# A change to a kernel

A Trainium2 kernel in raw Bass. Each change is traced through the code before it is run; then its result is given, and at the end why.

## The inputs

The reference program's inputs, by name, type and shape:

~~~text
x: float32 [8, 1024, 512]
cond_1024: float32 [8, 512]
L0_cond_base_layer: float32 [512, 512]
L0_cond_w1: float32 [512, 512]
L0_cond_b1: float32 [512]
L0_cond_w2: float32 [512, 8192]
L0_cond_b2: float32 [8192]
L0_cond_ln_g: float32 [512]
L0_cond_ln_b: float32 [512]
L1_cond_weight: float32 [512, 512]
~~~

## The kernel

This version passes the check below. Parts that the changes do not touch are left out, as marked.

~~~python
from contextlib import ExitStack
import concourse.bass as bass
from concourse import mybir
ALU = mybir.AluOpType
ACT = mybir.ActivationFunctionType
F32 = mybir.dt.float32
F32R = mybir.dt.float32r
P = 128
B = 8
T = 1024
D = 512
RANK = 8
KC = D // P
HALVES = 2
TH = T // HALVES
UNITS = 16
STORED = 5
BANKS = 4
RTMP = 2
LN_EPS = 1e-5
D_EPS = 1e-8
YS_SCALE = float(D) ** -0.5
STREAMS = 5
PAIRS = 4
RAW = 6
X_RING = 4
Q_RING = 8
FAST = (1, 3, 5, 7)
STEPS = (("a11", "b11", 0, True), ("a12", "b21", 2, True), ("s2", "t2", 0, False), ("s3", "t3", 2, True),
         ("s1", "t1", 0, False), ("s4", "b22", 0, False), ("a22", "t4", 2, False))
X_QUARTER = {"b11": (0, 0), "b21": (0, 1), "b12": (1, 0), "b22": (1, 1)}
X_LAST = {(0, 0): "t1", (0, 1): "t4", (1, 0): "t3", (1, 1): "b22"}
X_HOME = {"b11": (0, 0), "b21": (0, 1), "b22": (1, 1), "t1": (0, 0), "t3": (1, 0), "t4": (0, 1), "t2": "sum"}
Q_HOME = {"a11": (0, 0), "a12": (0, 1), "a22": (1, 1), "s2": (0, 0), "s3": (1, 0), "s4": (0, 1), "s1": "sum"}
ORDER = (1, 2, 3, 4, 0, 5, 6, 7)
W2_AFTER = {(1, 0): 3, (1, 2): 3, (2, 0): 3, (2, 2): 3, (3, 0): 4}
def cond_residual_kernel(nc, xT, condp, w0T, w0n, w1n, wm, w2u, b2q, out):
    ctx = ExitStack()
    with ctx:
        def sb(name, shape, dt=F32):
            return ctx.enter_context(nc.sbuf_tensor(name, shape, dt))
        def sem(name):
            return ctx.enter_context(nc.semaphore(name))
        base = sb("base", [P, STORED, KC, D])
        w0s = sb("w0s", [P, 2, KC, D], F32R)
        qs = sb("qs", [P, Q_RING, 2, D], F32R)
# ... lines 47 to 55 left out
        ysb = sb("ysb", [P, KC, 64])
        dib = sb("dib", [P, KC, 64])
        ones = sb("ones", [P, P])
        ident = sb("ident", [P, P])
        eye4 = sb("eye4", [P, 4, 4])
        q_sum = sb("q_sum", [P, 2, 2 * P])
        mask = sb("mask", [P, 2, 4])
        cond_prm = sb("cond_prm", [P, KC * B + 3 * KC])
        ys = sb("ys", [P, B, KC])
        dts = sb("dts", [P, B, KC])
        dinv = sb("dinv", [P, B, KC])
        lns = sb("lns", [P, 16, KC * B])
        cond = cond_prm[:, 0:KC * B].rearrange("p (k b) -> p k b", k=KC)
        prm = cond_prm[:, KC * B:].rearrange("p (i k) -> p i k", i=3)
        wms, w1sq, w0raw = base[:, 2], base[:, 3], base[:, 4]
        ysq, ae = [base[:, 1, 2, i * P:(i + 1) * P].rearrange("p (k c) -> p k c", k=KC) for i in range(2)]
        d2_rows, h_rows = base[:, 1, 2, 2 * P:3 * P], base[:, 1, 2, 3 * P:4 * P]
        b2s = base[0:16, 1, 3, :]
        hz = base[:, 3, 0, :].rearrange("p (u k r b) -> p u k r b", u=4, k=KC, r=4)
        d_spread = base[:, 3, 3, :].rearrange("p (k n) -> p k n", k=KC)
        w0nat = base[:, 4]
        asp, csp = qs[:, 4, 0], qs[:, 4, 1]
        perm = qs[:, 5, 0].rearrange("p (o m) -> p o m", o=4)
        sel3 = ysb[:, 0:2].rearrange("p k (q b) -> p (k q) b", b=4)
        sel2 = dib[0:16, 0:2].rearrange("p k c -> p (k c)")
        pairs = stream[:, 0:2].rearrange("p s (q o) n -> p (s q) o n", q=2)
        raw = [xr[:, 0], xr[:, 1], stream[:, 2, 0:2], stream[:, 2, 2:4], stream[:, 3, 0:2], stream[:, 3, 2:4]]
        streams = [stream[:, i] for i in range(4)] + [xr[:].rearrange("p c k n -> p (c k) n")]
        ab, ct, c_part = stream[:, 0, 0], stream[0:64, 0, 1], stream[0:64, 0, 2]
        tiles = [ctx.enter_context(nc.psum_tensor(f"tile{i}", [P, D], F32)) for i in range(BANKS)]
        acc2 = ctx.enter_context(nc.psum_tensor("acc2", [P, D], F32))
        spare = ctx.enter_context(nc.psum_tensor("spare", [P, D], F32))
        aux = [ctx.enter_context(nc.psum_tensor(f"aux{i}", [P, D], F32)) for i in range(2)]
        ranks = [aux[0], aux[1], acc2, spare]
        cond_loaded = sem("cond_loaded")
        w1_loaded = [sem(f"w1_loaded{i}") for i in range(KC)]
        w0_loaded = [sem(f"w0_loaded{i}") for i in range(KC)]
        w0n_loaded = sem("w0n_loaded")
        wm_loaded = sem("wm_loaded")
        b2_loaded = sem("b2_loaded")
        w2_loaded = [sem(f"w2_loaded{i}") for i in range(STREAMS)]
        x_loaded = [sem(f"x_loaded{i}") for i in range(RAW)]
        stored = [sem(f"stored{i}") for i in range(PAIRS)]
        consts_ready = sem("consts_ready")
        pool_step = sem("pool_step")
        mask_ready = sem("mask_ready")
        ys_ready = sem("ys_ready")
# ... lines 103 to 124 left out
        hz_ready = sem("hz_ready")
        acc2_steps = sem("acc2_steps")
        r_used = sem("r_used")
        r_scaled = sem("r_scaled")
        r_eyed = sem("r_eyed")
        r_hi = sem("r_hi")
        r_lo = sem("r_lo")
        tile_done = sem("tile_done")
        bank_free = sem("bank_free")
# ... lines 134 to 136 left out
        late_kept = sem("late_kept")
        ab_ready = sem("ab_ready")
        a_hi = sem("a_hi")
        a_lo = sem("a_lo")
# ... lines 141 to 157 left out
        EARLY = STORED * KC
# ... lines 159 to 200 left out
        def x_raw(b, home):
            return raw[raw_no[b, home] % RAW]
        def x_slot(b, x):
            return xs[:, x_op[b, x] % X_RING]
        def q_slot(b, q):
            return qs[:, q_op[b, q] % Q_RING]
        def q_raw(b, home):
            if home == "sum":
                return q_sum[:]
            i, j = home
            return base[:, (b - 1) % STORED, 2 * j:2 * j + 2, 2 * P * i:2 * P * i + 2 * P]
        def late_fast(b):
            return KC * len([f for f in FAST if STORED <= f <= b])
        def keep(b, cc):
            return (b - 1) * KC + cc + 1
        def rs_free(engine, b, kc):
            if b == 0:
                return
            if b > STORED:
                engine.wait_ge(r_used, 3 * b)
            elif kc < KC - 1:
                engine.wait_ge(r_used, 3 * (b - 1) + kc + 1)
            else:
                engine.wait_ge(tile_done, b * KC)
        block = ctx.enter_context(nc.Block())
        @block.sync
        def _(sp):
            def load_w2(unit):
                at = unit % STREAMS
                if unit >= STREAMS:
                    sp.wait_ge(acc2_steps, 1 + unit - STREAMS + 1)
                sp.dma_start(streams[at], w2u[unit]).then_inc(w2_loaded[at], 16)
            def load_x(b, h, cp):
                r = raw_no[b, (h, cp)]
                if r >= RAW:
                    sp.wait_ge(x_lo, raw_used[r - RAW])
                else:
                    sp.wait_ge(acc2_steps, 1 + UNITS - 1)
                sp.dma_start(raw[r % RAW], xT[b, h, cp]).then_inc(x_loaded[r % RAW], 16)
            sp.dma_start(cond_prm[:], condp).then_inc(cond_loaded, 16)
            sp.dma_start(w1s[:, 0], w1n[:, 0]).then_inc(w1_loaded[0], 16)
            sp.dma_start(w1s[:, 1], w1n[:, 1]).then_inc(w1_loaded[1], 16)
            sp.dma_start(w0raw[:, 1], w0T[:, 1]).then_inc(w0_loaded[1], 16)
            for kc in range(2, KC):
                sp.dma_start(w1s[:, kc], w1n[:, kc]).then_inc(w1_loaded[kc], 16)
            for kc in range(2, KC):
                sp.dma_start(w0raw[:, kc], w0T[:, kc]).then_inc(w0_loaded[kc], 16)
            sp.dma_start(wms, wm).then_inc(wm_loaded, 16)
            sp.dma_start(b2s, b2q).then_inc(b2_loaded, 16)
            for unit in range(UNITS):
                load_w2(unit)
            sp.wait_ge(w0_lo, KC)
            sp.dma_start(w0nat, w0n).then_inc(w0n_loaded, 16)
            def store_block(b, name, slot):
                h, oh = int(name[2]) - 1, int(name[1]) - 1
                sp.wait_ge(block_out, dve_no[b, name, 1])
                sp.dma_start(out[b, h, oh], pairs[:, slot]).then_inc(stored[slot], 16)
            for b in range(B):
                load_x(b, 0, 0)
                if b - 1 in FAST:
                    store_block(b - 1, "c11", 0)
                load_x(b, 0, 1)
                if b - 2 in FAST:
                    store_block(b - 2, "c21", 1)
# ... lines 265 to 270 left out
            if B - 1 in FAST:
                store_block(B - 1, "c11", 0)
                store_block(B - 1, "c22", 2)
                for m in range(2):
                    sp.wait_ge(block_out, dve_no[B - 1, "c21", m])
                    sp.dma_start(out[B - 1, 0, 1, :, m:m + 1], pairs[:, 1, m:m + 1]).then_inc(stored[1], 16)
            for i in range(PAIRS):
                sp.wait_ge(stored[i], 16 * (B + (i == (1 if B - 1 in FAST else PAIRS - 1))))
        @block.gpsimd
        def _(pool):
            nc.gpsimd.memset(ones[:], 1.0).then_inc(pool_step, 1)
            nc.gpsimd.memset(base[:, 1, 2, 0:2 * P], 0.0).then_inc(pool_step, 1)
            nc.gpsimd.memset(sel3, 0.0).then_inc(pool_step, 1)
            nc.gpsimd.memset(eye4[:], 0.0).then_inc(pool_step, 1)
            pool.wait_ge(pool_step, 4)
            nc.gpsimd.affine_select(out=ident[:], in_=ones[:], compare_op=ALU.is_equal, fill=0.0, base=0,
                                    pattern=[[-1, P]], channel_multiplier=1).then_inc(consts_ready, 1)
            nc.gpsimd.affine_select(out=sel3, in_=sel3, compare_op=ALU.not_equal, fill=1.0, base=0,
                                    pattern=[[-4, 32], [-1, 4]], channel_multiplier=1).then_inc(consts_ready, 1)
            nc.gpsimd.affine_select(out=eye4[:], in_=eye4[:], compare_op=ALU.not_equal, fill=1.0, base=0,
                                    pattern=[[-1, 4], [1, 4]], channel_multiplier=0).then_inc(consts_ready, 1)
            nc.gpsimd.affine_select(out=sel2, in_=ones[0:16, :], compare_op=ALU.is_ge, fill=0.0, base=0,
                                    pattern=[[1, P]], channel_multiplier=-8).then_inc(pool_step, 1)
            pool.wait_ge(pool_step, 5)
            nc.gpsimd.affine_select(out=sel2, in_=sel2, compare_op=ALU.is_ge, fill=0.0, base=7,
                                    pattern=[[-1, P]], channel_multiplier=8).then_inc(consts_ready, 1)
            pool.wait_ge(consts_ready, 4)
            for c in range(2):
                for g in range(2):
                    for q in range(2):
                        src = ident[:, q * 64:(q + 1) * 64].rearrange("p (r b) -> p r b", b=B)[:, :, 4 * g:4 * g + 4]
                        dst = perm[:, 2 * c + g].rearrange("p (u v r b) -> p u v r b", u=2, v=2, b=4)
                        for i in range(2):
                            at = dst[:, q, i] if c else dst[:, i, q]
                            nc.gpsimd.tensor_copy(at, src).then_inc(perm_ready, 1)
            pool.wait_ge(mask_ready, 1)
            for b in range(B):
                if b < 4:
                    pool.wait_ge(squared, 1)
                else:
                    pool.wait_ge(squared, 2)
                if b == 2:
                    pool.wait_ge(tile_done, EARLY)
                elif b > 2:
                    pool.wait_ge(ac_done, keep(b - 2, KC - 1))
                nc.gpsimd.tensor_scalar(amk[:, b % 2], asq[:, b // 4].bitcast(F32), mask[:, 0, b % 4:b % 4 + 1], None,
                                        ALU.mult).then_inc(amk_ready, 1)
        @block.scalar
        def _(act):
            nc.scalar.dma_start(w0raw[:, 0], w0T[:, 0]).then_inc(w0_loaded[0], 16)
            act.wait_ge(pool_step, 1)
            nc.scalar.activation(lns[:, 15, 0:1], ones[:, 0:1], ACT.Sqrt)
            def w0_high(kc):
                act.wait_ge(w0_eyed, kc + 1)
                nc.scalar.copy(w0s[:, 0, kc], w0raw[:, kc]).then_inc(w0_hi, 1)
            def r_high(b, kc):
                act.wait_ge(r_eyed, b * KC + kc + 1)
                rs_free(act, b, kc)
                nc.scalar.copy(rs[:, kc, 0], rtmp[:, kc % RTMP]).then_inc(r_hi, 1)
            def evacuate_base(b, chunks=range(KC)):
                for cc in chunks:
                    act.wait_ge(tile_done, b * KC + cc + 1)
                    nc.scalar.copy(base[:, b, cc, :], tiles[cc][:]).then_inc(bank_free, 1)
            def w1_square(kc):
                act.wait_ge(w1_loaded[kc], 16)
                nc.scalar.activation(w1sq[:, kc], w1s[:, kc], ACT.Square).then_inc(w1sq_ready, 1)
# ... lines 337 to 353 left out
            nc.scalar.activation(lns[:, 4], lns[:, 3], ACT.Sqrt).then_inc(d_root, 1)
            nc.scalar.activation(lns[:, 15, 0:1], ones[:, 0:1], ACT.Gelu)
            act.wait_ge(h_done, 1)
            nc.scalar.copy(h_rows, aux[1][:, P:2 * P]).then_inc(h_copied, 1)
# ... lines 358 to 372 left out
            def x_high(b, x):
                home = X_HOME[x] if b in FAST else x
                if b in FAST and x[0] == "t":
                    act.wait_ge(x_stepped, 4 * FAST.index(b) + {"t1": 1, "t3": 2, "t2": 3, "t4": 4}[x])
                else:
                    act.wait_ge(x_loaded[raw_no[b, home] % RAW], 16 * raw_loads[b, home])
                if x_op[b, x] >= X_RING:
                    act.wait_ge(tile_done, x_used[x_op[b, x] - X_RING])
                nc.scalar.copy(x_slot(b, x)[:, 0], x_raw(b, home)).then_inc(x_hi, 1)
            def squared_rows(to, g, bank, n):
                act.wait_ge(perm_done, n)
                nc.scalar.copy(to[:, g], bank[:]).then_inc(squared, 1)
            def q_high(b, q):
# ... lines 386 to 407 left out
                nc.scalar.copy(to, src).then_inc(p_hi, 1)
            act.wait_ge(ab_ready, 1)
            act.wait_ge(perm_ready, 16)
            nc.scalar.copy(asp[0:64, :], ab[64:128, :]).then_inc(a_hi, 1)
            nc.scalar.copy(asp[64:128, :], ab[64:128, :]).then_inc(a_hi, 1)
            evacuate_base(3)
            r_high(4, 3)
# ... lines 415 to 426 left out
            def evacuate_out(b, h, o):
                slot = 2 * h + o // 2
                act.wait_ge(tile_done, tile_no[b, h, o])
                if o % 2 == 0 and b > 0:
                    act.wait_ge(stored[slot], 16 * b)
                nc.scalar.activation(pairs[:, slot, o % 2], tiles[o][:], ACT.Copy,
                                     scale=dts[:, b, o:o + 1]).then_inc(bank_free, 1)
                alone = (b, slot) == (B - 1, PAIRS - 1)
                if o % 2 == 1 or alone:
                    part = slice(o % 2, o % 2 + 1) if alone else slice(0, 2)
                    act.wait_ge(bank_free, act_no[b, h, o])
                    nc.scalar.dma_start(out[b, h, o // 2, :, part], pairs[:, slot, part]).then_inc(stored[slot], 16)
            def evacuate_block(b, name, j, slot, oh):
                for m in range(2):
                    act.wait_ge(tile_done, tile_no[b, j, m])
                    if m == 0:
                        act.wait_ge(stored[slot], 16 * b)
                    o = 2 * oh + m
                    nc.scalar.activation(pairs[:, slot, m], tiles[m][:], ACT.Copy,
                                         scale=dts[:, b, o:o + 1]).then_inc(bank_free, 1)
            def plain_batch(b):
# ... lines 448 to 462 left out
                if n in FAST:
                    if late:
                        x_high(n, "b11")
                        x_high(n, "b21")
                        for cc in range(KC):
                            act.wait_ge(ac_done, keep(n, cc))
                            nc.scalar.copy(base[:, (n - 1) % STORED, cc], ranks[cc][:]).then_inc(late_kept, 1)
                    q_high(n, "a11")
                    q_high(n, "a12")
# ... lines 472 to 530 left out
        def _(dve):
            small = [0]
            def step(instruction):
                small[0] += 1
                instruction.then_inc(ln_step, 1)
                dve.wait_ge(ln_step, small[0])
            turn = [0]
            def d_next(instruction):
                turn[0] += 1
                instruction.then_inc(d_step, 1)
                dve.wait_ge(d_step, turn[0])
            def row(i, n=KC * B):
                return lns[:, i, 0:n]
            def by_chunk(i):
                return lns[:, i].rearrange("p (k b) -> p k b", k=KC)
            def turned(i):
                return aux[0][:, i * P:(i + 1) * P].rearrange("p (k c) -> p k c", k=KC)[:, :, 0:B]
            def over_chunks(i):
                return lns[:, i, 0:B].rearrange("p (k b) -> p k b", k=1).to_broadcast([P, KC, B])
            def over_partitions(i):
                return row(i, B).rearrange("p (b o) -> p b o", o=1)
            dve.wait_ge(cond_loaded, 16)
            step(nc.vector.tensor_reduce(over_partitions(14), cond.rearrange("p k b -> p b k"),
                                         mybir.AxisListType.X, ALU.add))
            nc.vector.tensor_scalar(ys[:].rearrange("p b k -> p k b"), cond, YS_SCALE, None,
                                    ALU.mult).then_inc(ys_ready, 1)
            dve.wait_ge(ys_ready, 1)
            dve.wait_ge(pool_step, 2)
            nc.vector.tensor_tensor(ysq[:, :, 0:B], ys[:].rearrange("p b k -> p k b"),
                                    ys[:].rearrange("p b k -> p k b"), ALU.mult).then_inc(ysq_ready, 1)
# ... lines 561 to 566 left out
            nc.vector.tensor_reduce(over_partitions(13), row(5).rearrange("p (k b) -> p b k", k=KC),
                                    mybir.AxisListType.X, ALU.add).then_inc(sum_done, 1)
            def add_two(kc):
                dve.wait_ge(w0_loaded[kc], 16)
                blk = w0raw[:, kc, kc * P:(kc + 1) * P]
                nc.vector.scalar_tensor_tensor(blk, ident[:], 2.0, blk, ALU.mult, ALU.add).then_inc(w0_eyed, 1)
            def w0_low(kc):
                dve.wait_ge(w0_hi, kc + 1)
                nc.vector.tensor_tensor(w0s[:, 1, kc], w0raw[:, kc], w0s[:, 0, kc].bitcast(F32),
                                        ALU.subtract).then_inc(w0_lo, 1)
            def r_scale(b, kc):
                n = b * KC + kc
                slot = rtmp[:, kc % RTMP]
                if n >= RTMP:
                    dve.wait_ge(r_lo, n + 1 - RTMP)
                scaled = nc.vector.tensor_scalar(slot, w1s[:, kc], ys[:, ORDER[b], kc:kc + 1], None, ALU.mult)
                if b == 0:
# ... lines 584 to 588 left out
                nc.vector.scalar_tensor_tensor(blk, ident[:], dinv[:, ORDER[b], kc:kc + 1], blk, ALU.mult,
                                               ALU.add).then_inc(r_eyed, 1)
            def r_low(b, kc):
                dve.wait_ge(r_hi, b * KC + kc + 1)
                nc.vector.tensor_tensor(rs[:, kc, 1], rtmp[:, kc % RTMP], rs[:, kc, 0].bitcast(F32),
                                        ALU.subtract).then_inc(r_lo, 1)
            def r_build(b):
                r_scale(b, 0)
                r_scale(b, 1)
                r_low(b, 0)
                r_scale(b, 2)
                r_low(b, 1)
                r_scale(b, 3)
                r_low(b, 2)
                r_low(b, 3)
            dve.wait_ge(consts_ready, 1)
            add_two(0)
            dve.wait_ge(w1_loaded[0], 16)
            r_scale(0, 0)
            dve.wait_ge(sum_done, 3)
            step(nc.vector.tensor_scalar(row(2, B), aux[0][:, 64:64 + B], 1.0 / D, LN_EPS, ALU.mult, ALU.add))
            w0_low(0)
            r_low(0, 0)
# ... lines 612 to 617 left out
            step(nc.vector.tensor_tensor(row(7, B), row(6, B), row(5, B), ALU.mult))
            step(nc.vector.scalar_tensor_tensor(row(0, B), row(7, B), 1.5, row(5, B), ALU.add, ALU.mult))
            w0_low(1)
            r_low(0, 1)
# ... lines 622 to 624 left out
            step(nc.vector.tensor_tensor(by_chunk(8), by_chunk(1), over_chunks(0), ALU.mult))
            step(nc.vector.tensor_tensor(by_chunk(9), by_chunk(8), prm[:, 1].to_broadcast([P, KC, B]), ALU.mult))
            nc.vector.tensor_tensor(ae[:, :, 0:B], by_chunk(9), prm[:, 2].to_broadcast([P, KC, B]),
                                    ALU.add).then_inc(ae_ready, 1)
            w0_low(2)
            r_low(0, 2)
# ... lines 631 to 635 left out
            dve.wait_ge(d2_turned, 1)
            d_next(nc.vector.tensor_scalar(by_chunk(3), turned(1), D_EPS, None, ALU.add))
            dve.wait_ge(d_root, 1)
            d_next(nc.vector.reciprocal(row(6), row(4)))
            d_next(nc.vector.scalar_tensor_tensor(row(7), row(6), -0.5, row(3), ALU.mult, ALU.mult))
            d_next(nc.vector.tensor_tensor(row(8), row(7), row(6), ALU.mult))
            d_next(nc.vector.scalar_tensor_tensor(dts[:].rearrange("p b k -> p k b"), by_chunk(8), 1.5, by_chunk(6),
                                                  ALU.add, ALU.mult))
            d_next(nc.vector.tensor_tensor(dinv[:].rearrange("p b k -> p k b"),
                                           dts[:].rearrange("p b k -> p k b"), by_chunk(3), ALU.mult))
            r_scale(1, 0)
            r_scale(1, 1)
            r_low(1, 0)
            r_scale(1, 2)
            r_low(1, 1)
            dve.wait_ge(h_turned, 1)
            nc.vector.tensor_tensor(by_chunk(11), turned(2), prm[:, 0].to_broadcast([P, KC, B]),
                                    ALU.add).then_inc(z_ready, 1)
            dve.wait_ge(h_ready, 1)
            dve.wait_ge(consts_ready, 4)
            for u in range(4):
                nc.vector.tensor_tensor(hz[:, u], lns[:, 15].rearrange("p (k o b) -> p k o b", k=KC, o=1)
                                        .to_broadcast([P, KC, 4, B]),
                                        eye4[:, u].rearrange("p (o r c) -> p o r c", o=1, c=1)
                                        .to_broadcast([P, KC, 4, B]), ALU.mult).then_inc(hz_ready, 1)
            r_scale(1, 3)
            r_low(1, 2)
            r_low(1, 3)
            for kc in range(KC):
                nc.vector.tensor_scalar(d_spread[:, kc], ident[:], dinv[:, ORDER[0], kc:kc + 1], None,
                                        ALU.mult).then_inc(spread_ready, 1)
            nc.vector.tensor_reduce(mask[:, 0], sel3.rearrange("p q b -> p b q"), mybir.AxisListType.X,
                                    ALU.add).then_inc(mask_ready, 1)
            r_build(2)
            r_build(3)
# ... lines 671 to 676 left out
            def fix_first(cc):
                dve.wait_ge(w0n_loaded, 16)
                blk = w0nat[:, cc, cc * P:(cc + 1) * P]
                nc.vector.scalar_tensor_tensor(blk, ident[:], 2.0, blk, ALU.mult, ALU.add).then_inc(first_fixed, 1)
                dve.wait_ge(first_fixed, 3 * cc + 1)
                dve.wait_ge(spread_done, 1)
                nc.vector.tensor_tensor(w0nat[:, cc], spare[:], w0nat[:, cc], ALU.mult).then_inc(first_fixed, 1)
                dve.wait_ge(first_fixed, 3 * cc + 2)
                dve.wait_ge(bank_free, cc + 1)
                nc.vector.tensor_tensor(base[:, 0, cc], base[:, 0, cc], w0nat[:, cc], ALU.add).then_inc(first_fixed, 1)
            def x_low(b, x):
                home = X_HOME[x] if b in FAST else x
                dve.wait_ge(x_hi, x_op[b, x] + 1)
                nc.vector.tensor_tensor(x_slot(b, x)[:, 1], x_raw(b, home), x_slot(b, x)[:, 0].bitcast(F32),
                                        ALU.subtract).then_inc(x_lo, 1)
            def x_sums(b):
                n = 4 * FAST.index(b)
                b11, b21, b12, b22, t2 = [x_raw(b, k) for k in ((0, 0), (0, 1), (1, 0), (1, 1), "sum")]
                dve.wait_ge(x_loaded[raw_no[b, (1, 0)] % RAW], 16 * raw_loads[b, (1, 0)])
                nc.vector.tensor_tensor(b11, b12, b11, ALU.subtract).then_inc(x_stepped, 1)
                dve.wait_ge(x_loaded[raw_no[b, (1, 1)] % RAW], 16 * raw_loads[b, (1, 1)])
                nc.vector.tensor_tensor(b12, b22, b12, ALU.subtract).then_inc(x_stepped, 1)
                dve.wait_ge(x_stepped, n + 1)
                nc.vector.tensor_tensor(t2, b22, b11, ALU.subtract).then_inc(x_stepped, 1)
                dve.wait_ge(x_stepped, n + 3)
                nc.vector.tensor_tensor(b21, b21, t2, ALU.subtract).then_inc(x_stepped, 1)
            def columns(to, by):
                return nc.vector.tensor_tensor(to[:].rearrange("p k (r b) -> p k r b", b=B),
                                               aux[0][:, 0:KC * 64].rearrange("p (k r b) -> p k r b", k=KC, b=B),
                                               by[:].rearrange("p b (k o) -> p k o b", o=1)
                                               .to_broadcast([P, KC, RANK, B]), ALU.mult)
            dve.wait_ge(acc2_steps, UNITS + 1)
            nc.vector.tensor_copy(ab, acc2[:]).then_inc(ab_ready, 1)
            r_low(4, 2)
            dve.wait_ge(a_hi, 2)
            nc.vector.tensor_tensor(asp[64:128, :], ab[64:128, :], asp[64:128, :].bitcast(F32),
                                    ALU.subtract).then_inc(a_lo, 1)
            dve.wait_ge(bt_done, 1)
            columns(ysb, ys).then_inc(cols_ready, 1)
            columns(dib, dinv).then_inc(cols_ready, 1)
            fix_first(0)
            r_low(4, 3)
            dve.wait_ge(c_halved, 1)
            nc.vector.tensor_tensor(ct, aux[1][0:64, :], c_part, ALU.add).then_inc(c_step, 1)
            dve.wait_ge(c_hi, 1)
            nc.vector.tensor_tensor(csp[64:128, :], ct, csp[0:64, :].bitcast(F32), ALU.subtract).then_inc(c_lo, 1)
            fix_first(1)
            x_low(0, (0, 0))
            x_low(0, (0, 1))
            def p_sum(b, cc):
                if b == ORDER[0]:
                    dve.wait_ge(first_fixed, 3 * cc + 3)
                dve.wait_ge(ac_done, keep(b, cc))
                dve.wait_ge(bank_free, keep(b, cc))
                nc.vector.tensor_tensor(base[:, b - 1, cc, :], ranks[cc][:], base[:, b - 1, cc, :],
                                        ALU.add).then_inc(p_summed, 1)
            def q_low(b, q):
                dve.wait_ge(p_hi, q_op[b, q] + 1)
                to, hi = q_slot(b, q)[:, 1], q_slot(b, q)[:, 0].bitcast(F32)
                if b in FAST:
                    src = q_raw(b, Q_HOME[q])
                    to, hi = [a.rearrange("p (k n) -> p k n", k=2) for a in (to, hi)]
                else:
                    src = tiles[q][:] if b == 0 else base[:, b - 1, q, :] if b < STORED else ranks[q][:]
                nc.vector.tensor_tensor(to, src, hi, ALU.subtract).then_inc(p_lo, 1)
            def fast_operands(b):
# ... lines 743 to 746 left out
                else:
# ... lines 748 to 750 left out
                    dve.wait_ge(late_kept, late_fast(b))
                nc.vector.tensor_tensor(q_sum[:], a21, a22, ALU.add).then_inc(q_stepped, 1)
                nc.vector.tensor_tensor(a21, a11, a21, ALU.subtract).then_inc(q_stepped, 1)
                q_low(b, "a11")
                q_low(b, "a12")
                dve.wait_ge(q_stepped, n + 1)
                nc.vector.tensor_tensor(a11, q_sum[:], a11, ALU.subtract).then_inc(q_stepped, 1)
                dve.wait_ge(q_stepped, n + 3)
                nc.vector.tensor_tensor(a12, a12, a11, ALU.subtract).then_inc(q_stepped, 1)
# ... lines 760 to 765 left out
            def finish_block(b, name, j, part, slot, oh):
                for m in range(2):
                    dve.wait_ge(tile_done, tile_no[b, j, m])
                    dve.wait_ge(bank_free, act_no[b, part, m])
                    to = pairs[:, slot, m]
                    o = 2 * oh + m
                    nc.vector.scalar_tensor_tensor(to, tiles[2 + m][:], dts[:, b, o:o + 1], to, ALU.mult,
                                                   ALU.add).then_inc(block_out, 1)
            for cc in range(KC):
                q_low(0, cc)
# ... lines 776 to 824 left out
            for b in range(B):
                if b in FAST:
                    fast_batch(b)
                else:
                    plain_batch(b)
        @block.tensor
        def _(pe):
            pe.wait_ge(pool_step, 1)
            def warm_up(n):
                for _ in range(n):
                    nc.tensor.matmul(tiles[BANKS - 1][:, 0:P], ones[:], ones[:], start=True, stop=True)
            def narrow(at, small, wide, ready=None):
                for kc in range(KC):
                    if ready:
                        pe.wait_ge(ready, kc + 1)
                    for g in range(KC):
                        last = nc.tensor.matmul(aux[1][32 * g:32 * g + 32, at * P:(at + 1) * P], small[:, kc],
                                                wide[:, kc, g * P:(g + 1) * P], start=kc == 0, stop=kc == KC - 1,
                                                skip_group_check=True)
                return last
            warm_up(6)
            pe.wait_ge(ln_step, 1)
            nc.tensor.matmul(aux[0][:, 0:B], ones[:], lns[:, 14, 0:B], start=True, stop=True).then_inc(sum_done, 1)
            warm_up(3)
            pe.wait_ge(sum_done, 2)
            nc.tensor.matmul(aux[0][:, 64:64 + B], ones[:], lns[:, 13, 0:B], start=True,
                             stop=True).then_inc(sum_done, 1)
            warm_up(4)
            units = [0]
            def w2_unit():
                u = units[0]
                units[0] += 1
                pe.wait_ge(hz_ready, u // 4 + 1)
                pe.wait_ge(w2_loaded[u % STREAMS], 16 * (u // STREAMS + 1))
                for g in range(4):
                    last = nc.tensor.matmul(acc2[32 * g:32 * g + 32, :], hz[:, u // 4, u % 4], streams[u % STREAMS][:, g, :],
                                            start=False, stop=True, skip_group_check=True)
                last.then_inc(acc2_steps, 1)
            def first_base(between):
                for kc in range(KC):
                    for u, v in ((0, 0), (1, 0), (0, 1)):
                        if (u, v) == (0, 0):
                            pe.wait_ge(w0_hi, kc + 1)
                            pe.wait_ge(r_hi, kc + 1)
                        elif v:
                            pe.wait_ge(r_lo, kc + 1)
                        else:
                            pe.wait_ge(w0_lo, kc + 1)
                        for cc in range(KC):
                            last = nc.tensor.matmul(tiles[cc][:], w0s[:, u, kc, cc * P:(cc + 1) * P], rs[:, kc, v],
                                                    start=kc == 0 and (u, v) == (0, 0),
                                                    stop=kc == KC - 1 and (u, v) == (0, 1))
                            if kc == KC - 1 and v:
                                last.then_inc(tile_done, 1)
                        if kc < KC - 1 and v:
                            last.then_inc(r_used, 1)
                        between(kc, u, v)
            def base_tiles(b, between):
                for kc in range(KC):
                    pe.wait_ge(r_lo, b * KC + kc + 1)
                    for cc in range(KC):
                        if kc == 0:
                            pe.wait_ge(bank_free, b * KC + cc + 1 - BANKS)
                        cols = slice(cc * P, (cc + 1) * P)
                        for u, v in ((0, 0), (0, 1), (1, 0)):
                            last = nc.tensor.matmul(tiles[cc][:], w0s[:, u, kc, cols], rs[:, kc, v],
                                                    start=kc == 0 and (u, v) == (0, 0),
                                                    stop=kc == KC - 1 and (u, v) == (1, 0))
# ... lines 893 to 897 left out
            def rank_free(b, cc):
                if b > STORED and b - 1 in FAST:
                    pe.wait_ge(late_kept, late_fast(b - 1) - KC + cc + 1)
                elif b > STORED:
                    pe.wait_ge(p_lo, q_op[b - 1, cc] + 1)
                elif b > 1:
                    pe.wait_ge(p_summed, keep(b - 1, cc))
                elif cc == KC - 1:
                    pe.wait_ge(first_fixed, 3 * KC)
            def rank_tile(b, cc, start=True):
                pe.wait_ge(amk_ready, b + 1)
                return nc.tensor.matmul((ranks[cc] if b else tiles[cc])[:], amk[:, b % 2, cc * P:(cc + 1) * P],
                                        csq[:, b // 4], start=start, stop=True)
            def rank(b, cc):
                rank_free(b, cc)
                rank_tile(b, cc).then_inc(ac_done, 1)
            def late_base(b, cc):
                if cc == 0:
                    pe.wait_ge(r_lo, b * KC + KC)
                rank_free(b, cc)
                cols = slice(cc * P, (cc + 1) * P)
                for kc in range(KC):
                    for u, v in ((0, 0), (0, 1), (1, 0)):
                        last = nc.tensor.matmul(ranks[cc][:], w0s[:, u, kc, cols], rs[:, kc, v],
                                                start=kc == 0 and (u, v) == (0, 0), stop=False)
                if cc == KC - 1:
                    last.then_inc(r_used, 3)
                rank_tile(b, cc, start=False).then_inc(ac_done, 1)
            def permute(bank, which, rows):
                nc.tensor.matmul(bank[:], perm[:, which], rows, start=True, stop=True).then_inc(perm_done, 1)
            def early(kc, u, v):
                if (kc, u, v) == (1, 0, 1):
                    pe.wait_ge(ysq_ready, 1)
                    narrow(0, ysq, w1sq, ready=w1sq_ready).then_inc(d2_done, 1)
                elif (kc, u, v) == (2, 0, 0):
                    pe.wait_ge(d2_copied, 1)
                    pe.wait_ge(consts_ready, 1)
                    nc.tensor.transpose(aux[0][:, P:2 * P], d2_rows, ident[:]).then_inc(d2_turned, 1)
                elif (kc, u, v) == (2, 0, 1):
                    pe.wait_ge(wm_loaded, 16)
                    pe.wait_ge(ae_ready, 1)
                    narrow(1, ae, wms).then_inc(h_done, 1)
                elif (kc, u, v) == (3, 1, 0):
                    pe.wait_ge(h_copied, 1)
                    nc.tensor.transpose(aux[0][:, 2 * P:3 * P], h_rows, ident[:]).then_inc(h_turned, 1)
            def with_w2(b, kc):
                if (b, kc) == (1, 0):
                    pe.wait_ge(b2_loaded, 16)
                    pe.wait_ge(consts_ready, 4)
                    nc.tensor.matmul(acc2[:], sel2, b2s, start=True, stop=True,
                                     skip_group_check=True).then_inc(acc2_steps, 1)
                elif (b, kc) == (1, 1):
                    pe.wait_ge(spread_ready, KC)
                    for c in range(KC):
                        last = nc.tensor.matmul(spare[:, c * P:(c + 1) * P], ones[:], d_spread[:, c], start=True,
                                                stop=True)
                    last.then_inc(spread_done, 1)
                for _ in range(W2_AFTER.get((b, kc), 0)):
                    w2_unit()
                if (b, kc) == (3, 3):
                    pe.wait_ge(ab_ready, 1)
                    for c in range(KC):
                        last = nc.tensor.transpose(aux[0][:, c * 64:(c + 1) * 64], ab[0:64, c * P:(c + 1) * P],
                                                   ident[0:64, 0:64])
                    last.then_inc(bt_done, 1)
            first_base(early)
            for b in range(1, 4):
                base_tiles(b, with_w2)
            def with_chain(kc):
                if kc == 0:
                    pe.wait_ge(cols_ready, 2)
                    for i in range(2):
                        for g in range(2):
                            c = 2 * g + i
                            nc.tensor.matmul(aux[1][64 * g:64 * g + 64, :], ysb[:, c], w1s[:, c], start=i == 0,
                                             stop=False, skip_group_check=True)
                    for i in range(2):
                        for g in range(2):
                            c = 2 * g + i
                            last = nc.tensor.matmul(aux[1][64 * g:64 * g + 64, c * P:(c + 1) * P], dib[:, c],
                                                    ident[:], start=False, stop=True, skip_group_check=True)
                    last.then_inc(c_done, 1)
                    pe.wait_ge(a_lo, 1)
                    permute(acc2, 0, asp)
                    permute(aux[0], 1, asp)
                elif kc == 1:
                    pe.wait_ge(c_lo, 1)
                    pe.wait_ge(squared, 2)
                    permute(acc2, 2, csp)
                    permute(aux[0], 3, csp)
            for kc in range(KC):
                pe.wait_ge(r_lo, 4 * KC + kc + 1)
                if kc == KC - 1:
                    pe.wait_ge(squared, 4)
                for cc in range(KC):
# ... lines 993 to 995 left out
                    for u, v in ((0, 0), (0, 1), (1, 0)):
                        last = nc.tensor.matmul(tiles[cc][:], w0s[:, u, kc, cols], rs[:, kc, v],
                                                start=kc == 0 and (u, v) == (0, 0), stop=False)
                    if kc == KC - 1:
                        rank_tile(0, cc, start=False).then_inc(tile_done, 1)
                    elif cc == KC - 1:
                        last.then_inc(r_used, 1)
                with_chain(kc)
            def bank_ready(b, j, m):
                at = j + m
                if b == 0:
                    pe.wait_ge(p_lo, at + 1)
                elif b - 1 in FAST:
                    pe.wait_ge(*((bank_free, act_no[b - 1, "c12", at]) if at < 2
                                 else (block_out, dve_no[b - 1, "c21", at - 2])))
                else:
                    pe.wait_ge(bank_free, act_no[b - 1, 1, at])
            def plain_batch(b):
                n = b + 1
                for h in range(HALVES):
                    for o in range(KC):
# ... lines 1017 to 1021 left out
                        for cc in range(KC):
# ... lines 1023 to 1026 left out
                            for u, v in ((0, 0), (0, 1), (1, 0)):
                                last = nc.tensor.matmul(tiles[o][:], q_slot(b, cc)[:, u, cols],
                                                        x_slot(b, (h, cc // 2))[:, v, cc % 2],
                                                        start=cc == 0 and (u, v) == (0, 0),
# ... lines 1031 to 1040 left out
            def fast_batch(b):
                n = b + 1
                for j, (q, x, bank, opens) in enumerate(STEPS):
                    pe.wait_ge(x_lo, x_op[b, x] + 1)
                    pe.wait_ge(p_lo, q_op[b, q] + 1)
                    for m in range(2):
# ... lines 1047 to 1052 left out
                        for k in range(2):
                            cols = slice(k * 2 * P + m * P, k * 2 * P + (m + 1) * P)
                            for u, v in ((0, 0), (0, 1), (1, 0)):
                                last = nc.tensor.matmul(tiles[bank + m][:], q_slot(b, q)[:, u, cols],
                                                        x_slot(b, x)[:, v, k],
                                                        start=opens and k == 0 and (u, v) == (0, 0),
                                                        stop=k == 1 and (u, v) == (1, 0), skip_group_check=True)
                        last.then_inc(tile_done, 1)
                    if STORED <= n < B and 1 <= j <= 4:
# ... lines 1062 to 1065 left out
                else:
                    plain_batch(b)
def kernel(**inputs):
    import numpy as np
    import concourse.bacc as bacc
    from concourse.bass_utils import run_bass_kernel_spmd
    def chunked(a):
        return np.ascontiguousarray(a.reshape(KC, P, -1).transpose(1, 0, 2))
    def columns(a):
        return np.ascontiguousarray(a.reshape(KC, P).T)
    a = {k: np.asarray(v) for k, v in inputs.items()}
    x = a["x"].reshape(B, HALVES, TH, 2, 2, P)
    x = np.ascontiguousarray(x.transpose(0, 1, 3, 5, 4, 2))
    w2 = a["L0_cond_w2"].reshape(KC, P, 2, D, 2, 4)[:, :, ::-1]
    w2 = np.ascontiguousarray(w2.transpose(5, 0, 1, 2, 4, 3)).reshape(UNITS, P, 4, D)
    b2 = np.ascontiguousarray(a["L0_cond_b2"].reshape(2, D, RANK)[::-1].transpose(0, 2, 1)).reshape(16, D)
    arrays = {
        "xT": x,
        "condp": np.concatenate([chunked(a["cond_1024"].T).reshape(P, -1)]
                                + [columns(a["L0_cond_" + k]) for k in ("b1", "ln_g", "ln_b")], axis=1),
        "w0T": chunked(a["L0_cond_base_layer"].T),
        "w0n": chunked(a["L0_cond_base_layer"]),
        "w1n": chunked(a["L1_cond_weight"]),
        "wm": chunked(a["L0_cond_w1"]),
        "w2u": w2,
        "b2q": b2,
    }
    nc = bacc.Bacc("TRN2", target_bir_lowering=False, num_devices=1)
    aps = {k: nc.dram_tensor(f"in_{k}", v.shape, F32, kind="ExternalInput").ap() for k, v in arrays.items()}
    out = nc.dram_tensor("out", (B, HALVES, 2, P, 2, TH), F32, kind="ExternalOutput").ap()
    cond_residual_kernel(nc, out=out, **aps)
    r = run_bass_kernel_spmd(nc, [{f"in_{k}": v for k, v in arrays.items()}], core_ids=[0])
    return np.ascontiguousarray(r.results[0]["out"].transpose(0, 1, 5, 2, 4, 3)).reshape(B, T, D)
~~~

## The check

Each version is built for the chip and then run in the instruction-level simulator with its race detector on. The run must end, and the outputs must be finite and agree with the reference within bounds. A version can fail by a data race, a semaphore race, a deadlock, NaN or inf, wrong values, a read of memory that it has not written, or a refusal by the build. The simulator fills memory that was never written with NaN and refuses most reads of bytes that still belong to an earlier tile.

## Change 1, to the kernel above

~~~diff
--- before.py
+++ after.py
@@ -70,14 +70,13 @@
         wms, w1sq, w0raw = base[:, 2], base[:, 3], base[:, 4]
         ysq, ae = [base[:, 1, 2, i * P:(i + 1) * P].rearrange("p (k c) -> p k c", k=KC) for i in range(2)]
         d2_rows, h_rows = base[:, 1, 2, 2 * P:3 * P], base[:, 1, 2, 3 * P:4 * P]
-        b2s = base[0:16, 1, 3, :]
         hz = base[:, 3, 0, :].rearrange("p (u k r b) -> p u k r b", u=4, k=KC, r=4)
         d_spread = base[:, 3, 3, :].rearrange("p (k n) -> p k n", k=KC)
         w0nat = base[:, 4]
         asp, csp = qs[:, 4, 0], qs[:, 4, 1]
         perm = qs[:, 5, 0].rearrange("p (o m) -> p o m", o=4)
+        b2s = q_sum[:].rearrange("p k n -> p (k n)")
         sel3 = ysb[:, 0:2].rearrange("p k (q b) -> p (k q) b", b=4)
-        sel2 = dib[0:16, 0:2].rearrange("p k c -> p (k c)")
         pairs = stream[:, 0:2].rearrange("p s (q o) n -> p (s q) o n", q=2)
         raw = [xr[:, 0], xr[:, 1], stream[:, 2, 0:2], stream[:, 2, 2:4], stream[:, 3, 0:2], stream[:, 3, 2:4]]
         streams = [stream[:, i] for i in range(4)] + [xr[:].rearrange("p c k n -> p (c k) n")]
@@ -228,14 +227,14 @@
             def load_w2(unit):
                 at = unit % STREAMS
                 if unit >= STREAMS:
-                    sp.wait_ge(acc2_steps, 1 + unit - STREAMS + 1)
+                    sp.wait_ge(acc2_steps, unit - STREAMS + 1)
                 sp.dma_start(streams[at], w2u[unit]).then_inc(w2_loaded[at], 16)
             def load_x(b, h, cp):
                 r = raw_no[b, (h, cp)]
                 if r >= RAW:
                     sp.wait_ge(x_lo, raw_used[r - RAW])
                 else:
-                    sp.wait_ge(acc2_steps, 1 + UNITS - 1)
+                    sp.wait_ge(acc2_steps, UNITS - 1)
                 sp.dma_start(raw[r % RAW], xT[b, h, cp]).then_inc(x_loaded[r % RAW], 16)
             sp.dma_start(cond_prm[:], condp).then_inc(cond_loaded, 16)
             sp.dma_start(w1s[:, 0], w1n[:, 0]).then_inc(w1_loaded[0], 16)
@@ -246,7 +245,8 @@
             for kc in range(2, KC):
                 sp.dma_start(w0raw[:, kc], w0T[:, kc]).then_inc(w0_loaded[kc], 16)
             sp.dma_start(wms, wm).then_inc(wm_loaded, 16)
-            sp.dma_start(b2s, b2q).then_inc(b2_loaded, 16)
+            sp.dma_start(q_sum[:].rearrange("(k b) h n -> k b (h n)", b=B),
+                         b2q.rearrange("k (o n) -> k o n", o=1).to_broadcast([16, B, D])).then_inc(b2_loaded, 16)
             for unit in range(UNITS):
                 load_w2(unit)
             sp.wait_ge(w0_lo, KC)
@@ -289,12 +289,7 @@
                                     pattern=[[-4, 32], [-1, 4]], channel_multiplier=1).then_inc(consts_ready, 1)
             nc.gpsimd.affine_select(out=eye4[:], in_=eye4[:], compare_op=ALU.not_equal, fill=1.0, base=0,
                                     pattern=[[-1, 4], [1, 4]], channel_multiplier=0).then_inc(consts_ready, 1)
-            nc.gpsimd.affine_select(out=sel2, in_=ones[0:16, :], compare_op=ALU.is_ge, fill=0.0, base=0,
-                                    pattern=[[1, P]], channel_multiplier=-8).then_inc(pool_step, 1)
-            pool.wait_ge(pool_step, 5)
-            nc.gpsimd.affine_select(out=sel2, in_=sel2, compare_op=ALU.is_ge, fill=0.0, base=7,
-                                    pattern=[[-1, P]], channel_multiplier=8).then_inc(consts_ready, 1)
-            pool.wait_ge(consts_ready, 4)
+            pool.wait_ge(consts_ready, 3)
             for c in range(2):
                 for g in range(2):
                     for q in range(2):
@@ -652,7 +647,7 @@
             nc.vector.tensor_tensor(by_chunk(11), turned(2), prm[:, 0].to_broadcast([P, KC, B]),
                                     ALU.add).then_inc(z_ready, 1)
             dve.wait_ge(h_ready, 1)
-            dve.wait_ge(consts_ready, 4)
+            dve.wait_ge(consts_ready, 3)
             for u in range(4):
                 nc.vector.tensor_tensor(hz[:, u], lns[:, 15].rearrange("p (k o b) -> p k o b", k=KC, o=1)
                                         .to_broadcast([P, KC, 4, B]),
@@ -705,8 +700,9 @@
                                                aux[0][:, 0:KC * 64].rearrange("p (k r b) -> p k r b", k=KC, b=B),
                                                by[:].rearrange("p b (k o) -> p k o b", o=1)
                                                .to_broadcast([P, KC, RANK, B]), ALU.mult)
-            dve.wait_ge(acc2_steps, UNITS + 1)
-            nc.vector.tensor_copy(ab, acc2[:]).then_inc(ab_ready, 1)
+            dve.wait_ge(b2_loaded, 16)
+            dve.wait_ge(acc2_steps, UNITS)
+            nc.vector.tensor_tensor(ab, acc2[:], b2s, ALU.add).then_inc(ab_ready, 1)
             r_low(4, 2)
             dve.wait_ge(a_hi, 2)
             nc.vector.tensor_tensor(asp[64:128, :], ab[64:128, :], asp[64:128, :].bitcast(F32),
@@ -849,7 +845,7 @@
             pe.wait_ge(sum_done, 2)
             nc.tensor.matmul(aux[0][:, 64:64 + B], ones[:], lns[:, 13, 0:B], start=True,
                              stop=True).then_inc(sum_done, 1)
-            warm_up(4)
+            warm_up(6)
             units = [0]
             def w2_unit():
                 u = units[0]
@@ -858,7 +854,7 @@
                 pe.wait_ge(w2_loaded[u % STREAMS], 16 * (u // STREAMS + 1))
                 for g in range(4):
                     last = nc.tensor.matmul(acc2[32 * g:32 * g + 32, :], hz[:, u // 4, u % 4], streams[u % STREAMS][:, g, :],
-                                            start=False, stop=True, skip_group_check=True)
+                                            start=u == 0, stop=True, skip_group_check=True)
                 last.then_inc(acc2_steps, 1)
             def first_base(between):
                 for kc in range(KC):
@@ -912,11 +908,11 @@
                 rank_free(b, cc)
                 rank_tile(b, cc).then_inc(ac_done, 1)
             def late_base(b, cc):
-                if cc == 0:
-                    pe.wait_ge(r_lo, b * KC + KC)
                 rank_free(b, cc)
                 cols = slice(cc * P, (cc + 1) * P)
                 for kc in range(KC):
+                    if cc == 0:
+                        pe.wait_ge(r_lo, b * KC + kc + 1)
                     for u, v in ((0, 0), (0, 1), (1, 0)):
                         last = nc.tensor.matmul(ranks[cc][:], w0s[:, u, kc, cols], rs[:, kc, v],
                                                 start=kc == 0 and (u, v) == (0, 0), stop=False)
@@ -942,10 +938,7 @@
                     nc.tensor.transpose(aux[0][:, 2 * P:3 * P], h_rows, ident[:]).then_inc(h_turned, 1)
             def with_w2(b, kc):
                 if (b, kc) == (1, 0):
-                    pe.wait_ge(b2_loaded, 16)
-                    pe.wait_ge(consts_ready, 4)
-                    nc.tensor.matmul(acc2[:], sel2, b2s, start=True, stop=True,
-                                     skip_group_check=True).then_inc(acc2_steps, 1)
+                    pe.wait_ge(consts_ready, 3)
                 elif (b, kc) == (1, 1):
                     pe.wait_ge(spread_ready, KC)
                     for c in range(KC):
~~~

### Trace

1. The diff, hunk by hunk.
 - Views: `b2s` moves from `base[0:16, 1, 3, :]` to all of `q_sum`, seen as [128, 512]. `sel2`, a view of `dib`, goes.
 - SP: the thresholds on `acc2_steps` in `load_w2` and `load_x` drop by one.
 - SP: the b2 DMA now writes 128 rows of `q_sum` from `b2q` broadcast 8 times.
 - Pool: two selects go, with the fifth `pool_step`, the fourth `consts_ready` and two waits. One wait becomes `consts_ready` 3.
 - DVE: the wait before `hz` becomes 3. `ab` becomes `acc2 + b2s` behind `b2_loaded` 16 and `acc2_steps` 16.
 - PE: `warm_up(4)` becomes 6; `w2_unit` starts at `u == 0`; `late_base` waits on `r_lo` per `kc`; the `sel2` matmul goes.

2. Value of the bias. The old `sel2[k, m]` is 1 where `m - 8k >= 0` and `7 - m + 8k >= 0`, so the matmul gave row m of `acc2` the row `b2[m // 8]`. The new destination `"(k b) h n -> k b (h n)", b=B` names partition 8k + b for source row k. Partition 0 gets row 0, partition 63 row 7, partition 127 row 15. The columns are h·256 + n on both sides, and `b2s` reads them in that order. Shapes are [16, 8, 512] on both sides. The values agree, if the elements land where the pattern names them.

3. Does the destination address what it names? Its dims are [8 rows, 16], [1 row, 8], [1, 512], so the second dim steps whole partitions. The Trainium skill's DMA page warns of this form on the SBUF side: it builds and runs, but the DGE takes the partition from dim 0 only and applies later steps inside that partition's row. On that reading only partitions 0, 8, ..., 120 would get b2, and the rest of `q_sum` would be unwritten when `ab` reads it. The source repeats, which is allowed. The page describes measured silicon, while the check runs in an instruction-level simulator. No printed line says which reading that simulator takes; under the flat reading all 128 rows are filled. This remains the main risk.

4. Ordering of `q_sum`. The writer is the SP DMA, `.then_inc(b2_loaded, 16)`; the semaphore has this one DMA. The reader is DVE after `dve.wait_ge(b2_loaded, 16)`, so the full count is met before the read. The next printed writer is `nc.vector.tensor_tensor(q_sum[:], a21, a22, ALU.add)` in `fast_operands`, later on the same DVE queue, which is strict FIFO. Many DVE instructions lie between, among them `columns` and `fix_first`, with waits. No printed line writes `q_sum` before the DMA. The write-after-read closes through waits: ACT waits for `ab_ready` before the copies that raise `a_hi`, and DVE waits for `a_hi` 2 before it goes on.

5. Counting `acc2_steps`. Formerly the bias matmul gave step 1 and unit u gave u + 2; now unit u gives u + 1. Unit 5 reuses stream 0 and waits for 1, which unit 0 gives. Unit 10 waits for 6, given by unit 5. Unit 15 waits for 11, given by unit 10. In `load_x`, 15 means units 0 to 14 are done. The raw slots lie in `xr` (units 4, 9, 14), stream 2 (2, 7, 12) and stream 3 (3, 8, 13). Unit 15 uses stream 0, which no raw slot touches. DVE waits for 16, so all units are in before `ab` overwrites `stream[:, 0, 0]`. `W2_AFTER` sums to 3+3+3+3+4 = 16. The counts agree.

6. `start=u == 0` in `w2_unit`. Unit 0 runs four matmuls with output partitions 32g to 32g+31, each over 512 columns. The Trainium skill's PSUM page gives the zero region as the bank times the quadrants written, so g = 1 does not clear the bits of g = 0. Each quadrant is started once and overwritten over the whole width; units 1 to 15 accumulate. Without the bias matmul nothing else has to open `acc2`. The next writer, `permute(acc2, 0, asp)`, stands behind `a_lo`, which follows the DVE read for `ab`. Closed.

7. Operands of the new add: `ab` in SBUF, `acc2` in PSUM, `b2s` in SBUF, all F32. There is one PSUM input, which VectorE may take. The two SBUF sides start at partition 0. Legal.

8. Removed pool code. Increments left in `pool_step` are 4; printed waits ask 1, 2 and 4. `consts_ready` has 3; printed waits ask 1 or 3. PE's former wait for 4 and DVE's wait for 4 are both lowered, so nothing printed starves. The perm copies read `ident`, the first select, behind `pool.wait_ge(consts_ready, 3)`. `hz` reads `eye4`, the third, behind 3. The mask reduction reads `sel3`, the second, later on the same DVE queue, so the wait for 3 covers it too.

9. The lost wait through `sel2` and `dib`. `dib` is now first written by `columns(dib, dinv)` over its whole [P, KC, 64], and no Pool write or PE read of it precedes that. `ysb` still holds `sel3`; its overwrite follows the DVE mask reduction behind `dve.wait_ge(a_hi, 2)`, which ACT meets only after `ab_ready` from a later DVE add, and the Pool select on it is covered by `consts_ready` 3. Nothing reads the old bytes.

10. The lost `pe.wait_ge(b2_loaded, 16)`. It guarded `base[0:16, 1, 3]` against the bias matmul. That DMA destination no longer exists, so `evacuate_base(1)`, which writes `base[:, 1, 3]`, meets no b2 transfer there.

11. `late_base`. For `cc == 0` the loop waits `r_lo` at 4b+1, 4b+2, 4b+3, 4b+4 before each `kc`; for b = 5 that is 21 to 24. `r_low` increments in `kc` order, so each wait covers the `rs` row then read. For `cc` 1 to 3 all four waits have passed on the same queue. Can this be circular? `rs_free` for b = 5 asks `r_used` 13, 14, 15 and `tile_done` 20, all from the base tiles of batch 0, which is `ORDER[4]`; for b = 6 it asks `r_used` 18, given when `late_base(5, 3)` ends. None depends on the group that is waiting. `rank_free(b, 0)` moves ahead of the `r_lo` waits, but both were required before the first matmul already, and its signals, `late_kept` or `p_lo`, concern batch b - 1. Parts of the batch functions are left out, so the order of the calls there is not judged.

12. `warm_up(6)` writes `tiles[3]` and reads `ones`, written before `pool_step` 1. It precedes `first_base` on the same queue, whose first matmul into that bank starts anew. It costs time only.

13. Weighing. Counts, accumulation, aliases and waits close. The riskiest new access is the b2 DMA into `q_sum`: its ordering is closed by `dve.wait_ge(b2_loaded, 16)`, and its named partitions give the right bias. Against it stands the skill's warning on partition steps in a later dim, which could leave rows unwritten and bring a read of unwritten memory or NaN in `ab`. The printed lines do not show that the simulator departs from the flat meaning of the pattern. The forecast is a pass, held with moderate confidence.

Verdict before the run: it passes the check (chance of passing: 64 in 100).

### Result

The version was refused by the build.

~~~text
AssertionError: Cannot rearrange SBTensorHandle or PSumTensorHandle across different partitions
  line 1089, in kernel: cond_residual_kernel(nc, out=out, **aps)
  line 225, in cond_residual_kernel: @block.sync
  line 248, in _: sp.dma_start(q_sum[:].rearrange("(k b) h n -> k b (h n)", b=B),
~~~

## Trying a fix

Step 3 suspected this destination; the build refuses it outright. Line 248 splits the 128 partitions of `q_sum` into 16 by 8 with `b=B`, which the message's rearrange forbids. The repair repeats `b2` on the host, so one plain DMA fills `b2s` with partitions in dim 0 alone.

~~~diff
--- before.py
+++ after.py
@@ -246,6 +246,5 @@
                 sp.dma_start(w0raw[:, kc], w0T[:, kc]).then_inc(w0_loaded[kc], 16)
             sp.dma_start(wms, wm).then_inc(wm_loaded, 16)
-            sp.dma_start(q_sum[:].rearrange("(k b) h n -> k b (h n)", b=B),
-                         b2q.rearrange("k (o n) -> k o n", o=1).to_broadcast([16, B, D])).then_inc(b2_loaded, 16)
+            sp.dma_start(b2s, b2q).then_inc(b2_loaded, 16)
             for unit in range(UNITS):
                 load_w2(unit)
@@ -1082,5 +1081,5 @@
         "wm": chunked(a["L0_cond_w1"]),
         "w2u": w2,
-        "b2q": b2,
+        "b2q": np.repeat(b2, B, axis=0),
     }
     nc = bacc.Bacc("TRN2", target_bir_lowering=False, num_devices=1)
~~~

Both DMA sides are now [128, 512], and `np.repeat` puts row m // 8 of `b2` on partition m, as the removed matmul did. The view `b2s` was already built before line 248 was reached. One DMA still gives `b2_loaded` its 16. What remains is a fault the refusal hid, in the `acc2_steps` counts, in `late_base` or in left-out lines; the printed waits close, so a pass is likely. Chance of passing: 85 in 100.

The patched version passed the check.

The pass confirms that the plain load into `b2s` builds and that the repeated rows give right values in the simulator; the patched version was not run on a chip. The patch cures the fault for the check. It gives up the broadcast inside the DMA: `b2q` grows to 128 rows on the host. Sixteen DMAs into eight-row slices, awaited at 256, were an untried alternative.

## Why change 1 failed

The builder's message gives the deciding rule: a `rearrange` of an `SBTensorHandle` or `PSumTensorHandle`, as raw Bass tensors in SBUF or PSUM are, may not go across its partitions, as the split of 128 into 16 by 8 does. The Trainium skill's SBUF page has the matching rule for compute operands, that partitions come from dim 0 alone. Before the change the load filled a 512-column slice of `base` on sixteen partitions, and the matmul with `sel2` spread it over the 128 rows of `acc2`, so no view had to split partitions.

On a chip. The build refuses this version, so no program exists and nothing reaches a chip.

The trace in hindsight. Step 3 found the right operand and the right property, that "the second dim steps whole partitions", but took "builds and runs" on the DMA page as covering this way of writing it. It asked only how the simulator would address the pattern; a refusal by the builder was never weighed, and step 13 turned the open question into a pass. The other printed SBUF `rearrange` calls keep `p` whole as the first dim, which was a hint. The page and the message differ on whether such a view can be built, and for this builder's `rearrange` the message decides.

Step 2's row map was right, and the patched version computes it on the host. The counts in steps 5 and 8 hold on recount. Step 1 miscounts the Pool waits: only `pool.wait_ge(pool_step, 5)` goes, and the wait on `consts_ready` drops from 4 to 3; nothing rests on this. Step 11 names `late_kept` or `p_lo` as the signals of `rank_free(b, 0)`; for its own case b = 5, which is not above `STORED`, the branch `b > 1` waits on `p_summed`. That signal also concerns batch b - 1, so nothing rests on this either.

To carry over. When a change calls `rearrange` on an SBUF or PSUM tensor of raw Bass (the message's `SBTensorHandle` or `PSumTensorHandle`), check that dim 0 stays one whole partition dim; a split such as `(k b)` there is refused by the build, whatever the data order would be.
